# A change to a kernel

A Trainium2 kernel in raw Bass. Each change is traced through the code before it is run; then its result is given, and at the end why.

## The inputs

From the reference program:

~~~python
kernel_name = 'mk_adaln_ffn_d4_seqx_r4_4dc4d3'
~~~

The reference program's inputs, by name, type and shape:

~~~text
x: float32 [32, 64, 1024]
cond_512: float32 [32, 128]
L0_cond_weights: float32 [4, 64, 64, 3]
L0_cond_biases: float32 [4, 64]
L0_cond_mod_w: float32 [4, 64, 128]
L0_cond_mod_b: float32 [4, 64]
L0_ffn_weight: float32 [1024, 1024]
L0_ffn_bias: float32 [1024]
L1_cond_weights: float32 [4, 64, 64, 3]
L1_cond_biases: float32 [4, 64]
L1_cond_mod_w: float32 [4, 64, 128]
L1_cond_mod_b: float32 [4, 64]
L1_ffn_base_w: float32 [1024, 1024]
L1_ffn_base_b: float32 [1024]
L1_ffn_A: float32 [64, 1024]
L1_ffn_B: float32 [16, 1024, 64]
L1_ffn_router_w: float32 [16, 1024]
L2_cond_weights: float32 [4, 64, 64, 3]
L2_cond_biases: float32 [4, 64]
L2_cond_mod_w: float32 [4, 64, 128]
L2_cond_mod_b: float32 [4, 64]
L2_ffn_W_base: float32 [1024, 1024]
L2_ffn_b_base: float32 [1024]
L2_ffn_W_router: float32 [8, 1024]
L2_ffn_b_router: float32 [8]
L2_ffn_lora_A: float32 [8, 1024, 16]
L2_ffn_lora_B: float32 [8, 16, 1024]
L3_cond_weights: float32 [4, 64, 64, 3]
L3_cond_biases: float32 [4, 64]
L3_cond_mod_w: float32 [4, 64, 128]
L3_cond_mod_b: float32 [4, 64]
L3_ffn_U1: float32 [1024, 256]
L3_ffn_V1: float32 [256, 5504]
L3_ffn_U2: float32 [2752, 256]
L3_ffn_V2: float32 [256, 1024]
L3_ffn_b1: float32 [5504]
L3_ffn_b2: float32 [1024]
~~~

## The kernel

This version passes the check below. Parts that the changes do not touch are left out, as marked.

~~~python
import itertools
from contextlib import ExitStack
import numpy as np
import concourse.bass as bass
from concourse import mybir
F32 = mybir.dt.float32
F32R = mybir.dt.float32r
BF16 = mybir.dt.bfloat16
I32 = mybir.dt.int32
U32 = mybir.dt.uint32
ALU = mybir.AluOpType
ACT = mybir.ActivationFunctionType
AX_X = mybir.AxisListType.X
AX_XY = mybir.AxisListType.XY
RED = bass.bass_isa.ReduceOp
DEPTH = 4
P = 128
B = 32
C = 64
L = 1024
NP = B // 2
KB = L // P
HALF = 512
STYLE = 128
NCONV = 4
TAPS = 3
# ... lines 27 to 45 left out
        self.sem, self.n = sem, 0
# ... lines 47 to 56 left out
def by_planes(t):
    return t.rearrange("p (m s) -> p s m", s=2)
def in_planes(t):
    return t.rearrange("p (s m) -> p s m", s=2)
# ... lines 61 to 64 left out
    for ahead in (2, 1, 0):
# ... lines 66 to 70 left out
def take_edges(g, XE, p, row, one):
    planes = in_planes(row)
    carry_over(g, XE[:, bass.ds(p, 1), 0, 2:XW].rearrange("p a (m s) -> p (a s) m", s=2), planes[:, :, 0:4],
               one)
    return carry_over(g, XE[:, bass.ds(p, 1), 2, 0:XW - 2].rearrange("p a (m s) -> p (a s) m", s=2),
                      planes[:, :, HALF - 4:HALF], one)
class Constants:
    def __init__(self, tile):
        self.XE = tile("XE", [P, NP, 3, XW])
        self.ones = tile("ones", [P, 1])
        self.ident = tile("ident", [P, P])
# ... lines 82 to 88 left out
        self.c_part = [tile("c_hi", [P, CW], F32R), tile("c_lo", [P, CW], F32R)]
        self.xin = tile("xin", [P, 2, HALF])
        self.c_raw = tile("c_raw", [P, CW])
# ... lines 92 to 102 left out
def program(nc, d, xs):
    with ExitStack() as root:
        sems = {}
        def sem(name):
            if name not in sems:
                sems[name] = root.enter_context(nc.semaphore(name))
            return sems[name]
        steps = {n: Steps(sem("steps_" + n)) for n in ("dve", "pool", "act")}
        ps = root.enter_context(nc.psum_tensor("ps", [P, 8, HALF], F32))
        K = Constants(lambda name, shape, dt=F32: root.enter_context(nc.sbuf_tensor(name, shape, dt)))
        packs = packed(xs[4])
        nbuf = 0
        for layer in range(DEPTH):
            with ExitStack() as keep:
                kept = {}
                def keep_sb(name, shape, dt):
                    kept[name] = keep.enter_context(nc.sbuf_tensor(f"{name}_{layer}", shape, dt))
                if layer == 0:
                    keep_sb("H_all", [P, NP, L], F32)
                    keep_sb("wq", [P, KB, L], BF16)
                    keep_sb("hmax", [P, NP], F32)
# ... lines 124 to 129 stand in the diff
                    keep_sb("res", [P, NP, R1], F32)
                    keep_sb("b_raw", [P, AHEAD, L], F32)
                if layer == 3:
                    keep_sb("pt_hi", [P, 2, B * C], F32R)
                    keep_sb("pt_lo", [P, 2, B * C], F32R)
                    keep_sb("v1", [P, 2, 2, 2, P], F32)
                    keep_sb("v1_hi", [P, 2, 2, 2, P], F32R)
                    keep_sb("v1_lo", [P, 2, 2, 2, P], F32R)
                    keep_sb("u2", [P, 2, RANK], F32)
                    keep_sb("u2_hi", [P, 2, RANK], F32R)
                    keep_sb("u2_lo", [P, 2, RANK], F32R)
                    keep_sb("b1", [P, 2, 2 * NIB], F32)
                    keep_sb("v2", [P, 2, L], F32)
                    keep_sb("v2_hi", [P, 2, L], F32R)
# ... lines 144 to 153 stand in the diff
                    nbuf += 1
                if layer == 3:
                    gated_ffn(nc, d, xs[nbuf], xs[nbuf + 1], kept, sem, steps, ps)
                    nbuf += 1
def prepare(nc, d, x_src, packs, K, kept, sem, steps, ps):
    with ExitStack() as ctx:
        def sb(name, shape, dt=F32):
            return ctx.enter_context(nc.sbuf_tensor("p_" + name, shape, dt))
        style = sb("style", [P, B])
        mod_w = sb("mod_w", [P, DEPTH, NCONV, 2, C])
        mod_b = sb("mod_b", [P, DEPTH, NCONV])
        wT = sb("wT", [P, DEPTH, NCONV, TAPS, C])
        w1n = sb("w1n", [P, DEPTH, TAPS, C])
        sq = sb("sq", [C, DEPTH, NCONV, TAPS, C])
        wsq = sb("wsq", [C, DEPTH, NCONV, 2, C])
        S = sb("S", [P, DEPTH, NCONV, B])
        S2 = sb("S2", [P, DEPTH, NCONV, B])
        var = sb("var", [P, DEPTH, NCONV, B])
# ... lines 172 to 182 stand in the diff
            sem("p_" + s) for s in (
                "style_loaded", "wt_loaded", "rest_loaded", "style_ps", "demod_in", "demod_ps", "var_ready", "std_ready",
                "zeros_ready", "sq_ready", "c3_ready", "c3t_ps", "act_built", "dve_built", "pool_built",
                "packed_away"))
        hi0_ready = sem("p_hi0_ready")
        xnat_loaded, xpl_ready, x_loaded = sem("l0_xnat_loaded"), sem("l0_xpl_ready"), sem("l0_x_loaded")
        n_style, n_wt, n_rest = 16 * (2 + 3 * DEPTH), 16 * 2 * DEPTH, 16 * 4 * DEPTH
# ... lines 190 to 194 left out
        def _(sp):
            sp.dma_start(style[:, :], d["style"]).then_inc(style_loaded, 16)
            for l in range(DEPTH):
                w = d[f"c{l}_mod_w"].rearrange("s (i c) -> s i c", i=NCONV)
                sp.dma_start(mod_w[:, l, :, :, :],
                             w.unsqueeze(2).broadcast_to([P, NCONV, 2, C])).then_inc(style_loaded, 16)
                for rows in (lo, hi):
                    sp.dma_start(mod_b[rows, l, :], d[f"c{l}_mod_b"]).then_inc(style_loaded, 16)
            sp.dma_start(K.ident[:, :], d["ident"]).then_inc(style_loaded, 16)
            sp.dma_start(kept["xnat"][:, :], x_src[0:P, :]).then_inc(xnat_loaded, 16)
            for l in range(DEPTH):
                for rows in (lo, hi):
                    sp.dma_start(K.cbias[rows, l, :], d[f"c{l}_bias"]).then_inc(rest_loaded, 16)
            rows = x_src.rearrange("(n p) l -> p n l", p=P)
            sp.wait_ge(zeros_ready, 1)
            sp.dma_start(K.XE[:, :, 0, 2:XW], rows[:, :, 0:XW - 2]).then_inc(sem("l0_xe_loaded"), 16)
            sp.dma_start(K.XE[:, :, 2, 0:XW - 2], rows[:, :, L - XW + 2:L]).then_inc(sem("l0_xe_loaded"), 16)
            sp.wait_ge(xpl_ready, 1)
            for s in range(2):
# ... lines 214 to 219 stand in the diff
            for l in range(1, DEPTH):
                sp.dma_start(packs[l - 1], c_full[:, l, :]).then_inc(packed_away, 16)
        @block.tensor
        def _(pe):
            pe.wait_ge(style_loaded, n_style)
            for l in range(DEPTH):
# ... lines 226 to 231 left out
            for l in range(DEPTH):
# ... lines 233 to 246 left out
        def _(act):
# ... lines 248 to 287 left out
            nc.scalar.activation(K.c_part[0][:, :], c_full[:, 0, :], ACT.Copy).then_inc(hi0_ready, 1)
        @block.vector
        def _(dve):
            def step(ins):
                steps["dve"](dve, ins)
# ... lines 293 to 364 left out
        def _(pool):
            def step(ins):
                steps["pool"](pool, ins)
# ... lines 368 to 373 left out
            carry_over(g, kept["xpl"][:, :, :], by_planes(kept["xnat"][:, :]), K.ones[:, :]).then_inc(xpl_ready, 1)
# ... lines 375 to 379 left out
            step(g.tensor_scalar(down[:, 0, :, :, :], wT[:, :, 3, :, :], 0.125, 1.0, ALU.mult, ALU.mult))
            step(g.tensor_scalar(down[:, 1, :, :, :], wT[:, :, 3, :, :], 0.375, 1.0, ALU.mult, ALU.mult))
            one, three = down[:, 0], down[:, 1]
            e = [sec(C4, t, lo, 0, C) for t in range(TAPS)]
            o = [sec(C4, t, hi, 0, C) for t in range(TAPS)]
# ... lines 385 to 391 left out
            copy(o[2], one[hi, :, 2, :])
            for t in range(TAPS):
                copy(sec(C4, t + 1, both, C, P), sec(C4, t, both, 0, C))
# ... lines 395 to 400 stand in the diff
    r0 = g0 - NP
    lay = f"l{layer}_"
    with_ffn = layer in (1, 2)
    with ExitStack() as ctx:
        def sb(name, shape, dt=F32):
            return ctx.enter_context(nc.sbuf_tensor(lay + name, shape, dt))
        def sb2(name, shape):
            return [sb(name + "_hi", shape, F32R), sb(name + "_lo", shape, F32R)]
        XE, ones, ident, c_part, c_raw, xin, Z = K.XE, K.ones, K.ident, K.c_part, K.c_raw, K.xin, K.Z[:, layer]
# ... lines 410 to 412 left out
        EY = sb("EY", [P, 3, 2, B])
        Xs = sb2("x", [P, 2, HALF + 2])
        Us = sb2("u", [P, 2, HALF + 4])
        Zs = sb2("z", [P, 2, TAPS, C])
        As = [sb("a_hi", [P, 2, 6 * C], F32R), sb("a_lo", [P, 2, 4 * C], F32R)]
# ... lines 418 to 424 stand in the diff
            qv = sb("qv", [P, HALF])
            qm = sb("qm", [P, HALF])
        else:
            stage = kept["b_raw"] if layer == 1 else sb("stage", [P, SLOTS, KB * SMALL[2] if layer == 2 else L])
        if with_ffn:
            carrier = sb("carrier", [P, 3])
            bias = sb("bias", [P, L])
# ... lines 432 to 460 left out
        with ExitStack() as early:
# ... lines 462 to 473 left out
            bias_n = sb_early("bias_n", [P, L]) if with_ffn else None
# ... lines 475 to 480 left out
        if with_ffn:
            xr = sb("xr", [P, L])
# ... lines 483 to 514 left out
        zeros_ready, chi_ready, clo_ready = sem("zeros_ready"), sem("chi_ready"), sem("clo_ready")
# ... lines 516 to 526 left out
        c_loaded = sem("c_loaded")
# ... lines 528 to 534 left out
        if layer == 0:
            half_loaded, xnat_loaded, xpl_ready, xe_loaded = (sem(lay + s) for s in (
# ... lines 537 to 543 left out
        if with_ffn:
            bias_loaded, small_read, ffn_done, xr_loaded, xr_biased, xo_ready, x_stored = (sem(s) for s in (
# ... lines 546 to 550 left out
        def _(sp):
            def load_next(p, free):
                sp.wait_ge(xl_ready, free)
                load_planes(sp, xin, x_loaded, x_src, p)
            def load_natural(p):
                if not (isinstance(p, int) and p == 0):
                    sp.wait_ge(xpl_ready, p)
                sp.dma_start(xnat[:, :], x_src[bass.ds(p * P, P), :]).then_inc(xnat_loaded, 16)
            def spread(p, free):
                sp.wait_ge(xpl_ready, p + 1)
                if free is not None:
                    sp.wait_ge(xl_ready, free)
                for s in range(2):
# ... lines 564 to 569 stand in the diff
                sp.dma_start(staged(k), chunks[k][0]).then_inc(chunk_loaded[k % SLOTS], 16)
            def load_pack():
                sp.dma_start(c_raw[:, :], pack).then_inc(c_loaded, 16)
            def load_residual(p):
                sp.dma_start(xr[:, :], x_src[bass.ds(p * P, P), :]).then_inc(xr_loaded, 16)
            def store(p):
                sp.wait_ge(xo_ready, r0 + p + 1)
                sp.dma_start(x_dst[bass.ds(p * P, P), :], xr[:, :]).then_inc(x_stored, 16)
            if with_ffn:
                sp.dma_start(bias_n[:, :], d[f"ffn{layer}_bias"].partition_broadcast(P)).then_inc(bias_loaded, 16)
            if layer == 1:
                sp.dma_start(iota[:, :], d["count16"].partition_broadcast(P)).then_inc(side[4], 16)
            if layer == 2:
                sp.dma_start(rank[:, :], d["count8"].partition_broadcast(P)).then_inc(side[4], 16)
                sp.dma_start(router_bias[:, :], d["ffn2_router_bias"].partition_broadcast(P)).then_inc(side[4], 16)
            for k in range(min(2, len(chunks))):
                load_chunk(k)
            if layer == 0:
                def load_blocks(a, b):
                    for k in range(a, b):
# ... lines 590 to 595 stand in the diff
                load_natural(2)
                load_blocks(1, AHEAD_W)
                spread(2, 4)
# ... lines 599 to 606 left out
            if with_ffn:
                sp.wait_ge(clo_ready, layer)
                load_pack()
                sp.wait_ge(c_loaded, 16 * (layer + 1))
                sp.wait_ge(ey_ready, n)
                load_residual(0)
            def iteration(p, first, ahead):
                if layer == 0:
                    if not first:
                        sp.wait_ge(side[2], p)
                    sp.dma_start(stage[:, :],
                                 d["ffn0_w_halves"][bass.ds(p * P, P), :]).then_inc(half_loaded, 16)
                if with_ffn and not first:
                    store(p - 1)
                if ahead > 1 and layer == 0 and not first:
                    spread(p + 2, 2 * (g0 + p) + 4)
                    if ahead > 2:
# ... lines 624 to 629 stand in the diff
                        sp.wait_ge(xe_taken, p)
                    load_residual(p)
            if layer == 3:
                for i in range(2):
                    load_gated(sp, d, kept, sem(f"f_w_loaded{i}"), i, i, P)
                sp.dma_start(kept["b1"][:, :, :],
                             d["ffn3_b1"].rearrange("p (g n) -> p g n", g=2)).then_inc(sem("f_const_loaded"), 16)
# ... lines 637 to 642 stand in the diff
                for k in range(AHEAD):
                    sp.dma_start(kept["b_raw"][:, k, :],
                                 d["ffn1_b"][k * P:(k + 1) * P, :]).then_inc(sem("e_b_ahead"), 16)
            if layer == 2:
                sp.wait_ge(xl_ready, 2 * (g0 + NP))
                load_planes(sp, xin, x_loaded, x_dst, 0)
# ... lines 649 to 652 left out
        def _(pe):
# ... lines 654 to 729 left out
            def weights_g(p):
                pe.wait_ge(al_ready, 2 * (g0 + p) + 2)
                if with_ffn and not (isinstance(p, int) and p < 2):
                    pe.wait_ge(xo_ready, r0 + p - 1)
# ... lines 734 to 875 left out
        def _(act):
# ... lines 877 to 898 left out
            def cross_g(p):
                act.wait_ge(g_done, 2 * (g0 + p) + 2)
                wait_pos(act, gl_ready, g0 + p)
                nc.scalar.activation(g_f[0:C, :, C:HALF], ps[C:P, 5:7, 0:TAPS7], ACT.Copy).then_inc(g_crossed, 1)
                nc.scalar.activation(g_f[C:P, :, 0:TAPS7], ps[0:C, 5:7, C:HALF], ACT.Copy).then_inc(g_crossed, 1)
            def split_g(p):
                act.wait_ge(g_summed, g0 + p + 1)
                nc.scalar.activation(Gs[0][:, :, :], g_f[:, :, :], ACT.Copy).then_inc(gh_ready, 1)
            def read_h(p, h):
                act.wait_ge(m_done, 2 * (g0 + p) + h + 1)
                nc.scalar.activation(hs[:, h, :], ps[:, 3 + h, :], ACT.Identity,
                                     bias=EY[:, 1, 0, bass.ds(h * NP + p, 1)],
                                     scale=dem3e[:, bass.ds(h * NP + p, 1)]).then_inc(hs_ready, 1)
            def split_h(p):
# ... lines 913 to 917 left out
                nc.scalar.activation(dst.rearrange("p k (h c) -> p h k c", h=2),
                                     ps[:, 3:5, :].rearrange("p h (k c) -> p h k c", c=C),
                                     ACT.Copy).then_inc(hh_ready, 1)
            def chunk(k):
                act.wait_ge(chunk_loaded[k % SLOTS], 16 * loads_of(k))
                nc.scalar.activation(chunks[k][1][0], staged(k), ACT.Copy).then_inc(chunk_hi, 1)
            def tail(p):
# ... lines 925 to 928 left out
                if layer == 2:
                    act.wait_ge(side[1], side0[1] + p + 1)
                    nc.scalar.activation(gsp[0][:, :], ps[:, 7, 3 * P:4 * P], ACT.Copy).then_inc(side[2], 1)
                if layer == 3:
                    act.wait_ge(small_done, r0 + p + 1)
                    nc.scalar.activation(pr[:, :], ps[:, 7, 0:RANK], ACT.Copy).then_inc(side[0], 1)
            def tail_p(p):
                act.wait_ge(side[1], side0[1] + p + 1)
                nc.scalar.activation(kept["pt_hi"][:, :, bass.ds(p * P, P)],
                                     ps[:, 7, 2 * P:4 * P].rearrange("p (r t) -> p r t", r=2),
                                     ACT.Copy).then_inc(side[2], 1)
            def next_weights():
                act.wait_ge(c_loaded, 16 * (layer + 1))
                act.wait_ge(c0_done, 2 * (g0 + NP))
                nc.scalar.activation(c_part[0][:, :], c_raw[:, :], ACT.Copy).then_inc(chi_ready, 1)
# ... lines 944 to 958 left out
            def quantise(i):
                act.wait_ge(half_loaded, 16 * (i + 1))
                act.wait_ge(side[3], i + 1)
                nc.scalar.activation(qv[:, :], stage[:, :], ACT.Copy, scale=wr[:, :]).then_inc(side[2], 1)
# ... lines 963 to 987 left out
            def iteration(p, first, ahead):
                if first:
                    first_pair()
                    return
# ... lines 992 to 997 stand in the diff
                    quantise(p - 1)
                read_h(p, 0)
                if ahead:
# ... lines 1001 to 1004 left out
                if ahead:
# ... lines 1006 to 1009 left out
                if ahead:
# ... lines 1011 to 1020 left out
            if layer == 3:
                act.wait_ge(sem("f_w_loaded0"), 48)
                nc.scalar.activation(kept["v1_hi"][:, 0, :, :, :].rearrange("p r g i -> p (r g) i"),
                                     kept["v1"][:, 0, :, :, :].rearrange("p r g i -> p (r g) i"),
                                     ACT.Copy).then_inc(sem("f_w_hi"), 1)
                nc.scalar.activation(kept["u2_hi"][:, 0, :], kept["u2"][:, 0, :], ACT.Copy).then_inc(sem("f_w_hi"), 1)
                tail_p(NP - 1)
        @block.vector
        def _(dve):
            def step(ins):
                steps["dve"](dve, ins)
# ... lines 1032 to 1035 left out
            def split_x(p):
                for h in range(2):
                    dve.wait_ge(xh_ready, 2 * (g0 + p) + h + 1)
                    v.scalar_tensor_tensor(Xs[1][:, h, 1:HALF + 1], xin[:, h, :], column(s_x, p, h),
                                           Xs[0][:, h, 1:HALF + 1].bitcast(F32), ALU.mult,
                                           ALU.subtract).then_inc(xl_ready, 1)
            def split_z(p):
                for h in range(2):
                    dve.wait_ge(zh_ready, 2 * (g0 + p) + h + 1)
                    v.scalar_tensor_tensor(Zs[1][:, h, :, :].rearrange("p k c -> p (k c)"),
                                           Z[:, :, :].rearrange("p k c -> p (k c)"), column(s_v, p, h),
                                           Zs[0][:, h, :, :].rearrange("p k c -> p (k c)").bitcast(F32), ALU.mult,
                                           ALU.subtract).then_inc(zl_ready, 1)
            def read_a(p):
                dve.wait_ge(ah_ready, 2 * (g0 + p) + 2)
                for h in range(2):
                    v.scalar_tensor_tensor(As[1][:, h, :], ps[:, 2, h * 4 * C:(h + 1) * 4 * C], column(s_p, p, h),
                                           As[0][:, h, C:5 * C].bitcast(F32), ALU.mult, ALU.subtract).then_inc(al_ready, 1)
            def read_u(p, h):
                dve.wait_ge(uh_ready, 2 * (g0 + p) + h + 1)
                v.scalar_tensor_tensor(Us[1][:, h, 1:HALF + 1], ps[:, h, :], column(s_u, p, h),
                                       Us[0][:, h, 1:HALF + 1].bitcast(F32), ALU.mult,
                                       ALU.subtract).then_inc(ul_ready, 1)
# ... lines 1059 to 1061 left out
            def split_g(p):
                dve.wait_ge(gh_ready, g0 + p + 1)
                v.tensor_tensor(Gs[1][:, :, :], g_f[:, :, :], Gs[0][:, :, :].bitcast(F32),
                                ALU.subtract).then_inc(gl_ready, 1)
            def split_h(p):
                dve.wait_ge(hh_ready, g0 + p + 1)
                if layer > 0:
                    parts = [hsp[i][:, :, :].rearrange("p k (h c) -> p k h c", h=2) for i in range(2)]
                    v.tensor_tensor(parts[1], ps[:, 3:5, :].rearrange("p h (k c) -> p k h c", c=C),
                                    parts[0].bitcast(F32), ALU.subtract).then_inc(hl_ready, 1)
# ... lines 1072 to 1075 left out
            def next_weights():
                dve.wait_ge(chi_ready, layer + 1)
                v.tensor_tensor(c_part[1][:, :], c_raw[:, :], c_part[0][:, :].bitcast(F32),
                                ALU.subtract).then_inc(clo_ready, 1)
            todo = iter(range(POOL_CHUNKS, len(chunks)))
            def some_chunks(count):
                for k in itertools.islice(todo, count):
                    dve.wait_ge(chunk_hi, ch0 + k + 1)
                    v.tensor_tensor(chunks[k][1][1], staged(k), chunks[k][1][0].bitcast(F32),
                                    ALU.subtract).then_inc(lo_by_dve, 1)
# ... lines 1086 to 1154 left out
            def tail(p):
# ... lines 1156 to 1187 left out
                if layer == 2:
# ... lines 1189 to 1215 left out
                    v.tensor_tensor(gsp[1][:, :], ps[:, 7, 3 * P:4 * P], gsp[0][:, :].bitcast(F32),
                                    ALU.subtract).then_inc(side[3], 1)
                    dve.wait_ge(side[3], side0[3] + p + 1)
                    v.tensor_copy(tau[:, 0:1], tau[:, 0:1]).then_inc(small_read, 1)
                if with_ffn:
                    dve.wait_ge(ffn_done, r0 + p + 1)
                    dve.wait_ge(xr_biased, r0 + p + 1)
                    x2 = xr[:, :].rearrange("p (s c m) -> p s c m", s=2, c=2)
                    v.tensor_tensor(x2, ps[:, 5:7, :].rearrange("p c (m s) -> p s c m", s=2), x2, ALU.add).then_inc(xo_ready, 1)
            def tail_p(p):
                dve.wait_ge(side[2], side0[2] + p + 1)
                cols = bass.ds(p * P, P)
                v.tensor_tensor(kept["pt_lo"][:, :, cols],
                                ps[:, 7, 2 * P:4 * P].rearrange("p (r t) -> p r t", r=2),
                                kept["pt_hi"][:, :, cols].bitcast(F32), ALU.subtract).then_inc(side[3], 1)
# ... lines 1231 to 1235 left out
            def quantise(i):
# ... lines 1237 to 1246 left out
                v.tensor_tensor(dst.rearrange("p a m -> p (a m)"), qv[:, :], qm[:, :],
                                ALU.subtract).then_inc(side[3], 1)
            def first_pair():
# ... lines 1250 to 1261 left out
                if layer == 0:
                    dve.wait_ge(side[0], KB)
                    v.tensor_reduce(qm[:, 0:1], wamax[:, :], AX_X, ALU.max).then_inc(side[4], 1)
# ... lines 1265 to 1278 left out
            def iteration(p, first, ahead):
# ... lines 1280 to 1282 left out
                if ahead:
                    read_a(p + 1)
                    split_x(p + 1)
                if ahead > 1:
# ... lines 1287 to 1292 stand in the diff
                        split_g(p + 1)
                if layer == 3:
                    tail_p(p - 1)
                if ahead:
                    read_u(p + 1, 0)
                split_h(p)
                if ahead:
# ... lines 1300 to 1302 left out
                elif with_ffn:
                    next_weights()
# ... lines 1305 to 1309 left out
            if layer == 3:
                dve.wait_ge(sem("f_w_hi"), 1)
                v.tensor_tensor(kept["v1_lo"][:, 0, :, :, :].rearrange("p r g i -> p (r g) i"),
                                kept["v1"][:, 0, :, :, :].rearrange("p r g i -> p (r g) i"),
                                kept["v1_hi"][:, 0, :, :, :].rearrange("p r g i -> p (r g) i").bitcast(F32),
                                ALU.subtract).then_inc(sem("f_w_lo"), 1)
                dve.wait_ge(sem("f_w_hi"), 2)
                v.tensor_tensor(kept["u2_lo"][:, 0, :], kept["u2"][:, 0, :], kept["u2_hi"][:, 0, :].bitcast(F32),
                                ALU.subtract).then_inc(sem("f_w_lo"), 1)
                tail_p(NP - 1)
        @block.gpsimd
        def _(pool):
            def step(ins):
                steps["pool"](pool, ins)
# ... lines 1324 to 1330 left out
            for t in Us:
                step(g.memset(t[:, :, 0:1].bitcast(F32), 0.0))
                last = g.memset(t[:, :, HALF + 1:HALF + 4].bitcast(F32), 0.0)
# ... lines 1334 to 1339 left out
            step(g.memset(ve_f[:, :, :], 0.0))
            g.memset(EY[:, :, :, :], 0.0).then_inc(zeros_ready, 1)
            if layer == 0:
# ... lines 1343 to 1357 stand in the diff
            pool.wait_ge(ey_ready, n)
            def patch(p):
                for h in range(2):
                    pool.wait_ge(hs_ready, 2 * (g0 + p) + h + 1)
                    carry_over(g, hs[:, h, :].rearrange("p (a b) -> p a b", b=2)[:, 0:HALF // 2:HALF // 2 - 1, :],
                               EY[:, 0:3:2, :, bass.ds(h * NP + p, 1)].rearrange("p s m a -> p s (m a)"),
                               ones[:, :]).then_inc(hs_patched, 1)
            def iteration(p, first, ahead):
# ... lines 1366 to 1371 stand in the diff
                if layer == 2:
# ... lines 1373 to 1379 stand in the diff
            return ctx.enter_context(nc.sbuf_tensor("q_" + name, shape, dt))
        amax = sb("amax", [P, 2])
        inv = sb("inv", [P, 3])
# ... lines 1383 to 1398 stand in the diff
        def turns(eng, body):
            body(0, 0, True)
            body(1, 1, True)
            with eng.Fori(1, NP // 2) as j:
                for s in range(2):
# ... lines 1404 to 1412 stand in the diff
            load(0, 0)
            load(1, 1)
            with sp.Fori(0, NP // 2 - 1) as j:
# ... lines 1416 to 1419 left out
            load_planes(sp, K.xin, sem("x_loaded"), x_dst, 0)
            store(NP - 2, 0)
            store(NP - 1, 1)
            for s in range(2):
# ... lines 1424 to 1450 stand in the diff
                    act.wait_ge(quant_ready, p - 1)
                nc.scalar.activation(value[:, s, :].unsqueeze(1), H_all[:, bass.ds(p, 1), :], ACT.Copy,
                                     scale=inv[:, 1:2]).then_inc(value_ready, 1)
            turns(act, body)
        @block.vector
# ... lines 1456 to 1465 stand in the diff
            dve.wait_ge(inv_ready, 1)
            def quantise(p, s, first):
                dve.wait_ge(value_ready, p + 1)
                v.tensor_scalar(magic[:, s, :].bitcast(I32), value[:, s, :].bitcast(I32), 0x7F800000, None,
                                ALU.bitwise_and).then_inc(mask_ready, 1)
                dve.wait_ge(mask_ready, p + 1)
                v.tensor_scalar(magic[:, s, :], magic[:, s, :], 2.0 ** -6, 1.5 * 2 ** 20, ALU.max,
                                ALU.mult).then_inc(magic_ready, 1)
                dve.wait_ge(magic_ready, p + 1)
                v.tensor_tensor(value[:, s, :], value[:, s, :], magic[:, s, :], ALU.add).then_inc(sum_ready, 1)
                dve.wait_ge(sum_ready, p + 1)
                if not first:
                    dve.wait_ge(mm_done, p - 1)
                v.tensor_tensor(quant[:, s, :, :].rearrange("p k t -> p (k t)"), value[:, s, :],
# ... lines 1480 to 1492 stand in the diff
            finish(0, 0, True)
            quantise(2, 0, False)
            finish(1, 1, True)
            with dve.Fori(1, NP // 2 - 1) as j:
# ... lines 1497 to 1500 left out
            quantise(NP - 1, 1, False)
            finish(NP - 2, 0, False)
# ... lines 1503 to 1508 stand in the diff
                    pe.wait_ge(xo_ready, p - 1)
                for k in range(KB):
                    for o in range(2):
                        mm = nc.tensor.matmul(ps[:, 2 * s + o, :], quant[:, s, k, :],
                                              wq[:, k, o * HALF:(o + 1) * HALF],
                                              start=(k == 0), stop=(k == KB - 1))
                mm.then_inc(mm_done, 1)
            turns(pe, body)
def expert_delta(nc, d, x_src, x_dst, K, kept, sem, steps, ps):
    comb, res = kept["comb"], kept["res"]
    with ExitStack() as ctx:
        def sb(name, shape, dt=F32):
            return ctx.enter_context(nc.sbuf_tensor("e_" + name, shape, dt))
        ident = K.ident
# ... lines 1523 to 1526 left out
        xr = sb("xr", [P, 2, L])
        xo = sb("xo", [P, 2, L])
        b_dram = d["ffn1_b"].rearrange("(k p) o -> k p o", p=P)
        (b_hi, b_lo, g_ready, t_done, gh_ready, gl_ready, mm_done, xo_ready, edges_taken) = (
            sem("e_" + s) for s in ("b_hi", "b_lo", "g_ready", "t_done", "gh_ready", "gl_ready",
                                    "mm_done", "xo_ready", "edges_taken"))
        loaded, xr_loaded, stored = ([sem(f"e_{n}{s}") for s in range(2)] for n in (
# ... lines 1534 to 1538 left out
        def _(sp):
            def load(p, s):
                sp.dma_start(xr[:, s, :], x_src[bass.ds(p * P, P), :]).then_inc(xr_loaded[s], 16)
            def store(p, s):
                sp.wait_ge(xo_ready, p + 1)
                sp.dma_start(x_dst[bass.ds(p * P, P), :], xo[:, s, :]).then_inc(stored[s], 16)
# ... lines 1545 to 1553 left out
            load_planes(sp, K.xin, sem("x_loaded"), x_dst, 0)
# ... lines 1555 to 1559 left out
        def _(pe):
# ... lines 1561 to 1569 left out
            def product(p, s, first):
                pe.wait_ge(gl_ready, p + 1)
                if not first:
                    pe.wait_ge(xo_ready, p - 1)
# ... lines 1574 to 1680 left out
def gated_ffn(nc, d, x_src, x_dst, kept, sem, steps, ps):
    pt = [kept["pt_hi"], kept["pt_lo"]]
    T = B * C // 2
    NT = T // P
    with ExitStack() as ctx:
        def sb(name, shape, dt=F32):
            return ctx.enter_context(nc.sbuf_tensor("f_" + name, shape, dt))
        v1, u2, b1, v2 = (kept[n] for n in ("v1", "u2", "b1", "v2"))
        v1sp, u2sp, v2sp = ([kept[n + "_hi"], kept[n + "_lo"]] for n in ("v1", "u2", "v2"))
        bias_n = sb("bias_n", [P, L])
        bias = sb("bias", [P, L])
# ... lines 1692 to 1695 left out
        xr = sb("xr", [P, NT, L])
        xo = sb("xo", [P, 2, L])
# ... lines 1698 to 1705 left out
        xr_loaded = [sem(f"f_xr_loaded{k}") for k in range(NT // 2)]
# ... lines 1707 to 1742 left out
        def _(pe):
            for half in range(2):
# ... lines 1745 to 1774 left out
                def body(i, n, s, first, short):
                    for g in range(2):
                        gate_up(n, s, g, short)
                        if not first:
                            project(i - 1, n - 1, 1 - s, g, False)
# ... lines 1780 to 1799 left out
        def _(act):
# ... lines 1801 to 1813 left out
            def silu(i, n, g, m):
                act.wait_ge(gu_done, 2 * n + g + 1)
                nc.scalar.activation(gate[0:m, g, :], ps[0:m, 2 * g, :], ACT.Silu,
                                     bias=b1[0:m, 0, bass.ds(2 * i + g, 1)]).then_inc(silu_ready, 1)
# ... lines 1818 to 1824 left out
            for half in range(2):
                def body(i, n, s, first, short):
                    m = rows_of(short)
                    next_short = isinstance(i, int) and i == NIB - 2
                    silu(i, n, 0, m)
                    if not short:
                        split_v1(n + 1, 1 - s, next_short)
                    act_hi(n, 0, m)
                    silu(i, n, 1, m)
                    act_hi(n, 1, m)
                    if not short:
                        split_u2(n + 1, 1 - s, next_short)
# ... lines 1837 to 1847 left out
        def _(dve):
# ... lines 1849 to 1870 left out
            for half in range(2):
                def body(i, n, s, first, short):
                    m = rows_of(short)
                    next_short = isinstance(i, int) and i == NIB - 2
                    multiply(i, n, 0, m)
                    if not short:
                        split_v1(n + 1, 1 - s, next_short)
                    multiply(i, n, 1, m)
                    if not short:
                        split_u2(n + 1, 1 - s, next_short)
# ... lines 1881 to 1900 left out
        def _(pool):
# ... lines 1902 to 1904 left out
            for half in range(2):
                def body(i, n, s, first, short):
                    m = rows_of(short)
                    for g in range(2):
                        pool.wait_ge(ah_ready, 2 * n + g + 1)
                        nc.gpsimd.tensor_tensor(asp[1][0:m, g, :], prod[0:m, g, :],
                                                asp[0][0:m, g, :].bitcast(F32),
                                                ALU.subtract).then_inc(al_ready, 1)
# ... lines 1913 to 1952 left out
def kernel(**inputs):
# ... lines 1954 to 1961 left out
    xs = [d["x"]]
    for i in range(n_buf - 1):
        xs.append(nc.dram_tensor(f"x_{i + 1}", (B * C, L), F32, kind="Internal").ap())
    xs.append(nc.dram_tensor("out", (B * C, L), F32, kind="ExternalOutput").ap())
# ... lines 1966 to 1968 left out
~~~

## The check

Each version is built for the chip and then run in the instruction-level simulator with its race detector on. The run must end, and the outputs must be finite and agree with the reference within bounds. A version can fail by a data race, a semaphore race, a deadlock, NaN or inf, wrong values, a read of memory that it has not written, or a refusal by the build. The simulator fills memory that was never written with NaN and refuses most reads of bytes that still belong to an earlier tile. The race detector takes semaphore waits and drains, with what follows from them, as order. Queue order serves between TensorE's matmuls and transposes, except in the row-tile case below; on another engine it does not order a compute instruction's write after an earlier compute instruction's read, whatever the distance. It also counts as data races, when nothing orders them, two engines on one PSUM bank and 32-partition quadrant, reads included; two matmuls from different row tiles of one tiling mode into one bank and quadrant; and two Pool instructions in which different Q7 cores both read or both write the same 16 partitions, the cores being counted from each operand's start partition. A wait on an engine's compute instruction covers its earlier compute instructions. Most reads of SBUF or PSUM bytes last written under another tensor's name are refused, padding included.

## Change 1, to the kernel above

~~~diff
--- before.py
+++ after.py
@@ -124,6 +124,8 @@
                     keep_sb("w_inv", [P, 1], F32)
                     keep_sb("xnat", [P, L], F32)
                     keep_sb("xpl", [P, 2, HALF], F32)
+                    keep_sb("bias", [P, 2, HALF], F32)
+                    keep_sb("xb", [P, 2, HALF], F32)
                     prepare(nc, d, xs[0], packs, K, kept, sem, steps, ps)
                 if layer == 1:
                     keep_sb("comb", [P, NP, E1], F32)
@@ -144,10 +146,10 @@
                     keep_sb("v2_lo", [P, 2, L], F32R)
                 writes_x = layer in (1, 2)
                 pack = packs[layer] if layer < 3 else None
-                conv_phase(nc, layer, d, xs[nbuf], xs[nbuf + 1] if writes_x else None, pack, K, kept, sem, steps, ps)
+                conv_phase(nc, layer, d, xs[nbuf], xs[nbuf + 1] if writes_x or layer == 0 else None, pack, K, kept, sem, steps, ps)
                 nbuf += writes_x
                 if layer == 0:
-                    fp8_ffn(nc, d, xs[nbuf], xs[nbuf + 1], K, kept, sem, steps, ps)
+                    fp8_ffn(nc, xs[nbuf + 1], K, kept, sem, steps, ps)
                     nbuf += 1
                 if layer == 1:
                     expert_delta(nc, d, xs[nbuf], xs[nbuf + 1], K, kept, sem, steps, ps)
@@ -172,11 +174,10 @@
         std = sb("std", [P, DEPTH, NCONV, B])
         dem = sb("dem", [P, DEPTH, NCONV, B])
         tmp = sb("tmp", [P, DEPTH, NCONV, B])
-        upn = sb("upn", [P, 2, DEPTH, TAPS, C])
-        upt = sb("upt", [P, 2, DEPTH, TAPS, C])
-        down = sb("down", [P, 2, DEPTH, TAPS, C])
         mark = sb("mark", [P, 1])
         H_flat = kept["H_all"][:, :, :].rearrange("p n l -> p (n l)")
+        upn, upt, down = (H_flat[:, i * 2 * DEPTH * TAPS * C:(i + 1) * 2 * DEPTH * TAPS * C].rearrange(
+            "p (f l k c) -> p f l k c", f=2, l=DEPTH, k=TAPS) for i in range(3))
         c_full = H_flat[:, NP * L - DEPTH * CW:NP * L].rearrange("p (l c) -> p l c", l=DEPTH)
         (style_loaded, wt_loaded, rest_loaded, style_ps, demod_in, demod_ps, var_ready, std_ready, zeros_ready, sq_ready,
          c3_ready, c3t_ps, act_built, dve_built, pool_built, packed_away) = (
@@ -214,6 +215,8 @@
                 for h in range(2):
                     sp.dma_start(K.xin[s * C:s * C + C, h, :],
                                  kept["xpl"][h * C:h * C + C, s, :]).then_inc(x_loaded, 16)
+            sp.dma_start(kept["xb"][:, :, :].rearrange("p s m -> p (s m)"),
+                         d["ffn0_bias"].partition_broadcast(P)).then_inc(sem("l0_bias_loaded"), 16)
             sp.wait_ge(act_built, 1)
             sp.wait_ge(dve_built, 1)
             sp.wait_ge(pool_built, 1)
@@ -395,6 +398,12 @@
             for t in range(TAPS - 1):
                 copy(K.Z[:, :, TAPS - 1 - t, :], sec(C4, t, both, 0, C))
             g.tensor_copy(K.Z[:, :, 0, :], sec(C4, TAPS - 1, both, 0, C)).then_inc(pool_built, 1)
+            pool.wait_ge(sem("l0_bias_loaded"), 16)
+            step(g.tensor_copy(kept["bias"][:, :, :],
+                               by_planes(kept["xb"][:, :, :].rearrange("p s m -> p (s m)"))))
+            pool.wait_ge(xpl_ready, 1)
+            g.tensor_tensor(kept["xb"][:, :, :], kept["xpl"][:, :, :], kept["bias"][:, :, :],
+                            ALU.add).then_inc(sem("l0_xb_ready"), 1)
 def conv_phase(nc, layer, d, x_src, x_dst, pack, K, kept, sem, steps, ps):
     g0 = NP * layer
     n = layer + 1
@@ -418,7 +427,8 @@
         Gs = sb2("g", [P, 2, HALF])
         g_f = sb("g_f", [P, 2, HALF])
         if layer == 0:
-            xnat, xpl = kept["xnat"], kept["xpl"]
+            xnat, xpl, xb = kept["xnat"], kept["xpl"], kept["xb"]
+            xb_ready, xb_stored = sem("l0_xb_ready"), sem("l0_xb_stored")
             stage = sb("stage", [P, HALF])
             wamax = sb("wamax", [P, KB])
             wr = sb("wr", [P, 1])
@@ -564,6 +574,10 @@
                     for h in range(2):
                         sp.dma_start(xin[s * C:s * C + C, h, :],
                                      xpl[h * C:h * C + C, s, :]).then_inc(x_loaded, 16)
+            def store_biased(p):
+                sp.wait_ge(xb_ready, p + 1)
+                sp.dma_start(x_dst[bass.ds(p * P, P), :],
+                             xb[:, :, :].rearrange("p s m -> p (s m)")).then_inc(xb_stored, 16)
             def load_chunk(k):
                 if k >= SLOTS:
                     wait_lo(sp, k - SLOTS)
@@ -590,6 +604,7 @@
                         if k >= AHEAD_W:
                             sp.wait_ge(side[0], k - AHEAD_W + 1)
                         sp.dma_start(whole_block(k), w0_dram[k]).then_inc(block_loaded[k % AHEAD_W], 16)
+                store_biased(0)
                 load_natural(1)
                 load_blocks(0, 1)
                 spread(1, 2)
@@ -624,6 +639,8 @@
                         load_natural(p + 3)
                 elif ahead > 1 and layer > 0:
                     load_next(p + 2, 2 * (g0 + p) + 4)
+                if layer == 0 and ahead:
+                    store_biased(p + 1)
                 if with_ffn and not first:
                     sp.wait_ge(x_stored, 16 * (r0 + p))
                     if layer == 2:
@@ -637,6 +654,8 @@
                 sp.dma_start(kept["v2"][:, :, :],
                              d["ffn3_v2"].rearrange("(r p) o -> p r o", p=P)).then_inc(sem("f_const_loaded"), 16)
             over_pairs(sp, iteration)
+            if layer == 0:
+                sp.wait_ge(xb_stored, 16 * NP)
             if layer == 1:
                 for k in range(len(chunks) - SLOTS, len(chunks)):
                     wait_lo(sp, k)
@@ -992,6 +1011,8 @@
                 if ahead:
                     read_a(p + 1)
                     split_x(p + 1)
+                elif layer == 0:
+                    next_weights()
                 if ahead > 1:
                     split_z(p + 2)
                 if layer == 0:
@@ -1287,6 +1308,8 @@
                     split_z(p + 2)
                 if layer == 0:
                     quantise(p - 1)
+                    if not ahead:
+                        next_weights()
                 if ahead:
                     sum_g(p + 1)
                     if layer == 0:
@@ -1343,15 +1366,21 @@
                 def planes(p):
                     pool.wait_ge(xnat_loaded, 16 * (p + 1))
                     wait_pos(pool, x_loaded, x_dmas * p)
+                    pool.wait_ge(xb_ready, p)
                     carry_over(g, xpl[:, :, :], by_planes(xnat[:, :]), ones[:, :]).then_inc(xpl_ready, 1)
+                def biased(p):
+                    pool.wait_ge(xpl_ready, p + 1)
+                    pool.wait_ge(xb_stored, 16 * p)
+                    g.tensor_tensor(xb[:, :, :], xpl[:, :, :], kept["bias"][:, :, :], ALU.add).then_inc(xb_ready, 1)
                 planes(1)
+                biased(1)
                 planes(2)
             def chunk(k):
                 pool.wait_ge(chunk_hi, ch0 + k + 1)
                 g.tensor_tensor(chunks[k][1][1], staged(k), chunks[k][1][0].bitcast(F32),
                                 ALU.subtract).then_inc(lo_by_pool, 1)
             if with_ffn:
-                pool.wait_ge(bias_loaded, 16 * n)
+                pool.wait_ge(bias_loaded, 16 * layer)
                 step(g.tensor_copy(in_planes(bias[:, :]), by_planes(bias_n[:, :])))
             for k in range(min(POOL_CHUNKS, len(chunks))):
                 chunk(k)
@@ -1366,6 +1395,8 @@
                 if layer == 0 and ahead > 1 and not first:
                     planes(p + 2)
                 patch(p)
+                if layer == 0 and ahead > 1:
+                    biased(p + 2)
                 if with_ffn:
                     pool.wait_ge(xr_loaded, 16 * (r0 + p + 1))
                     g.tensor_tensor(xr[:, :], xr[:, :], bias[:, :], ALU.add).then_inc(xr_biased, 1)
@@ -1373,7 +1404,7 @@
                     pool.wait_ge(xo_ready, r0 + p + 1)
                     take_edges(g, XE, p, xr[:, :], ones[:, :]).then_inc(xe_taken, 1)
             over_pairs(pool, iteration)
-def fp8_ffn(nc, d, x_src, x_dst, K, kept, sem, steps, ps):
+def fp8_ffn(nc, x_dst, K, kept, sem, steps, ps):
     H_all, wq, hmax, w_inv = (kept[n] for n in ("H_all", "wq", "hmax", "w_inv"))
     with ExitStack() as ctx:
         def sb(name, shape, dt=F32):
@@ -1383,16 +1414,13 @@
         value = sb("value", [P, 2, L])
         magic = sb("magic", [P, 2, L])
         quant = sb("quant", [P, 2, KB, P], BF16)
-        bias_n = sb("bias_n", [P, L])
-        bias = sb("bias", [P, L])
         xr = sb("xr", [P, 2, L])
-        xb = sb("xb", [P, 2, L])
         xo = sb("xo", [P, 2, L])
-        names = ("bias_loaded", "amax_part", "amax_all", "inv_ready", "value_ready", "mask_ready", "magic_ready",
+        names = ("amax_part", "amax_all", "inv_ready", "value_ready", "mask_ready", "magic_ready",
                  "sum_ready", "quant_ready", "q_mm_done", "q_xo_ready")
-        (bias_loaded, amax_part, amax_all, inv_ready, value_ready, mask_ready, magic_ready, sum_ready,
+        (amax_part, amax_all, inv_ready, value_ready, mask_ready, magic_ready, sum_ready,
          quant_ready, mm_done, xo_ready) = (sem(s) for s in names)
-        xr_biased, bias_ready, edges_taken = sem("q_xr_biased"), sem("q_bias_ready"), sem("q_edges_taken")
+        edges_taken = sem("q_edges_taken")
         xr_loaded = [sem(f"q_xr_loaded{s}") for s in range(2)]
         stored = [sem(f"q_stored{s}") for s in range(2)]
         block = ctx.enter_context(nc.Block())
@@ -1404,9 +1432,8 @@
                     body(2 * j + s, s, False)
         @block.sync
         def _(sp):
-            sp.dma_start(bias_n[:, :], d["ffn0_bias"].partition_broadcast(P)).then_inc(bias_loaded, 16)
             def load(p, s):
-                sp.dma_start(xr[:, s, :], x_src[bass.ds(p * P, P), :]).then_inc(xr_loaded[s], 16)
+                sp.dma_start(xr[:, s, :], x_dst[bass.ds(p * P, P), :]).then_inc(xr_loaded[s], 16)
             def store(p, s):
                 sp.wait_ge(xo_ready, p + 1)
                 sp.dma_start(x_dst[bass.ds(p * P, P), :], xo[:, s, :]).then_inc(stored[s], 16)
@@ -1424,27 +1451,12 @@
                 sp.wait_ge(stored[s], 8 * NP)
         @block.gpsimd
         def _(pool):
-            pool.wait_ge(amax_part, 1)
-            nc.gpsimd.partition_all_reduce(amax[:, 1:2], amax[:, 0:1], P, RED.max).then_inc(amax_all, 1)
-            pool.wait_ge(bias_loaded, 16)
-            nc.gpsimd.tensor_copy(in_planes(bias[:, :]), by_planes(bias_n[:, :])).then_inc(bias_ready, 1)
-            pool.wait_ge(bias_ready, 1)
-            def take(p, s):
-                pool.wait_ge(xo_ready, p + 1)
-                take_edges(nc.gpsimd, K.XE, p, xo[:, s, :], K.ones[:, :]).then_inc(edges_taken, 1)
-            def body(p, s, first):
-                if not first:
-                    take(p - 2, s)
-                pool.wait_ge(xr_loaded[s], 8 * (p - s) + 16)
-                nc.gpsimd.tensor_tensor(in_planes(xb[:, s, :]), by_planes(xr[:, s, :]), in_planes(bias[:, :]),
-                                        ALU.add).then_inc(xr_biased, 1)
-            turns(pool, body)
-            take(NP - 2, 0)
-            take(NP - 1, 1)
+            with pool.Fori(0, NP // 2) as j:
+                for s in range(2):
+                    pool.wait_ge(xo_ready, 2 * j + s + 1)
+                    take_edges(nc.gpsimd, K.XE, 2 * j + s, xo[:, s, :], K.ones[:, :]).then_inc(edges_taken, 1)
         @block.scalar
         def _(act):
-            act.wait_ge(sem("c_loaded"), 16)
-            nc.scalar.activation(K.c_part[0][:, :], K.c_raw[:, :], ACT.Copy).then_inc(sem("chi_ready"), 1)
             act.wait_ge(inv_ready, 1)
             def body(p, s, first):
                 if not first:
@@ -1456,10 +1468,8 @@
         def _(dve):
             v = nc.vector
             v.tensor_reduce(amax[:, 0:1], hmax[:, :], AX_X, ALU.max).then_inc(amax_part, 1)
-            dve.wait_ge(sem("chi_ready"), 1)
-            v.tensor_tensor(K.c_part[1][:, :], K.c_raw[:, :], K.c_part[0][:, :].bitcast(F32),
-                            ALU.subtract).then_inc(sem("clo_ready"), 1)
             dve.wait_ge(amax_all, 1)
+            steps["dve"](dve, v.tensor_reduce(amax[:, 1:2], ps[:, 7, 0:P], AX_X, ALU.max))
             steps["dve"](dve, v.tensor_scalar(inv[:, 0:1], amax[:, 1:2], 1e-12, 1.0 / FP8_MAX, ALU.max, ALU.mult))
             steps["dve"](dve, v.reciprocal(inv[:, 1:2], inv[:, 0:1]))
             v.tensor_tensor(inv[:, 2:3], inv[:, 0:1], w_inv[:, :], ALU.mult).then_inc(inv_ready, 1)
@@ -1480,13 +1490,13 @@
                                 magic[:, s, :], ALU.subtract).then_inc(quant_ready, 1)
             def finish(p, s, first):
                 dve.wait_ge(mm_done, p + 1)
-                dve.wait_ge(xr_biased, p + 1)
+                dve.wait_ge(xr_loaded[s], 8 * (p - s) + 16)
                 if not first:
                     dve.wait_ge(stored[s], 8 * (p - s))
                     dve.wait_ge(edges_taken, p - 1)
                 v.scalar_tensor_tensor(xo[:, s, :].rearrange("p (t c m) -> p t c m", t=2, c=2),
                                        ps[:, 2 * s:2 * s + 2, :].rearrange("p c (m t) -> p t c m", t=2),
-                                       inv[:, 2:3], xb[:, s, :].rearrange("p (t c m) -> p t c m", t=2, c=2),
+                                       inv[:, 2:3], xr[:, s, :].rearrange("p (t c m) -> p t c m", t=2, c=2),
                                        ALU.mult, ALU.add).then_inc(xo_ready, 1)
             quantise(0, 0, True)
             quantise(1, 1, True)
@@ -1503,6 +1513,9 @@
             finish(NP - 1, 1, False)
         @block.tensor
         def _(pe):
+            pe.wait_ge(amax_part, 1)
+            nc.tensor.transpose(ps[:, 7, 0:P], amax[:, 0:1].broadcast_to([P, P]),
+                                K.ident[:, :]).then_inc(amax_all, 1)
             def body(p, s, first):
                 pe.wait_ge(quant_ready, p + 1)
                 if not first:
~~~

### Trace

1. Hunks in order.
- Layer 0 keeps `bias` and `xb`, each [P,2,512] F32.
- `conv_phase` gets `xs[1]` as `x_dst` in layer 0, and `fp8_ffn` loses `x_src` and `d`.
- In `prepare`, `upn/upt/down` become views of `H_flat`. The bias is loaded into `xb`, copied by planes to `bias`, then `xb = xpl + bias` with `l0_xb_ready`.
- The conv SP gains `store_biased`, and the conv Pool gains `biased` and a wait in `planes`.
- `next_weights` runs in layer 0 on ACT and DVE and leaves fp8.
- The `bias_loaded` wait becomes `16 * layer`.
- fp8 loses the Pool bias add, loads `xr` from `x_dst`, shortens the Pool loop, and finds the maximum with a PE transpose into bank 7 and a DVE reduce.

2. Views in `H_flat`. Each is 2*4*3*64 = 1536 elements, so three cover 0..4607 of 16384. `c_full` starts at 16384 - 4*CW. Overlap needs CW above 2944; CW is in a left-out line. The inner sizes multiply to 1536, so the rearrange is legal, and `down[:, 0]` and `one[hi, :, 2, :]` index an AP as before. The tensor name is H_all for both writes and reads. H_all's real data comes only in `conv_phase`, after the prepare block.

3. Space. Prepare loses 3*6144 = 18432 B and gains 8192 B. The fp8 phase loses 16384 B (`bias_n`, `bias`, `xb`) and gains 8192 B. Conv layer 0 gains 8192 B; its total cannot be formed, since several allocations are left out. That stays an open risk.

4. Prepare, bias. SP puts the bias DMA after the spread of pair 0, waiting on nothing that Pool does after `pool_built`. Pool waits `l0_bias_loaded` 16, copies natural to planes into `bias` through `step`, waits `xpl_ready` 1, then overwrites `xb`. Is the overwrite ordered after the copy's read? `step` passes the instruction to `steps["pool"]` together with the engine; its body is left out, but it is the same device that orders `one` and `three` from `down`. Then `l0_xb_ready` = 1.

5. Conv start, layer 0. SP: `store_biased(0)` waits `xb_ready` 1 and stores. `load_natural(1)` waits `xpl_ready` 1. `spread(1, 2)` waits `xpl_ready` 2. Pool: `planes(1)` waits `xnat_loaded` 32, the spread of pair 0 and `xb_ready` 1, so `biased(0)` has read `xpl`; it gives `xpl_ready` 2. `biased(1)` waits `xpl_ready` 2 and `xb_stored` 16, and gives `xb_ready` 2. `planes(2)` waits `xb_ready` 2 and gives 3, which frees `spread(2, 4)`. No cycle here.

6. Loop trips. p=0: Pool patches, then `biased(2)` waits `xb_stored` 32; SP's trip 0 has `store_biased(1)`, which needs `xb_ready` 2, already present. That gives `xb_ready` 3.
Middle p=6: SP `spread(8, ...)` needs `xpl_ready` 9 from `planes(8)`. That needs `xb_ready` 8 from `biased(7)` in Pool's trip 5, which needs `store_biased(6)` in SP's trip 5. Then `store_biased(7)` needs `xb_ready` 8. Pool `biased(8)` waits `xb_stored` 128, stores 0..7, all issued by then.
p=13: `biased(15)` waits 240 and gives `xb_ready` 16. p=14: `ahead` is 1, `store_biased(15)` waits 16. p=15 stores nothing. Sixteen stores match `xb_stored` 256.

7. Can an increment of a later store satisfy an earlier wait? Store p cannot be issued before `biased(p)`, which itself waits for all p earlier stores. At most one store is in flight, so the shared semaphore is unambiguous, the concern the Trainium skill (DMA: Bandwidth & Descriptors) raises for two DMAs on one semaphore.

8. Pool hazards. `xpl` write then read: `xpl_ready` p+1. `xpl` read then next write: `xb_ready` p. `xb` write after the DMA's read: `xb_stored`. The SP spread only reads `xpl`, alongside another read. Every pair carries a wait.

9. Moved weight split. ACT at p=15 waits `c_loaded` 16 and `c0_done` 32, then writes `c_part[0]`. DVE waits `chi_ready` 1 and writes `c_part[1]`. Is c0 of pair 15 finished without ACT's trip 15? The two `read_u` calls for pair 15 are in trip 14, so c0 of pair 15 is consumed there. ACT then does `quantise(14)`; DVE does its `quantise(14)` first and then waits `chi_ready`, already posted by ACT. No crossing.
Who loads `c_raw` in layer 0? fp8 never had `pack`, yet waited `c_loaded` 16, so a layer-0 load exists in conv's left-out lines. If it stood behind `over_pairs(sp, ...)`, SP's trip 15 wait on `side[2]` 15 would close a cycle with ACT's `next_weights`. The deciding line is left out, either before the loop (599 to 606) or after it. A load before the loop clears it.

10. Counts. `chi_ready` and `clo_ready` each reach 1 in layer 0, as layer 1's `clo_ready >= layer` wants. In layer 1 the first `bias_loaded` increment is now conv's own: 16 = 16*1; layer 2: 32. Both fit.

11. fp8 data. The row stored is `xpl + bias` in plane order; `xr` is loaded flat, so `finish` reads the (t c m) view that `xb` had. The sum `x + bias` is unchanged. `nbuf` is 0 through conv, so both phases name `xs[1]`. SP waited all stores with 256 before the conv block ended. Store of row block p follows `xo_ready` p+1, which follows the wait on `xr_loaded`, so the in-place DRAM reuse is ordered.

12. `xr` slot reuse. The load loop (1416 to 1419) is left out, but it cannot name the deleted `xr_biased`. Ordering by `store`'s `xo_ready` now covers DVE's read of `xr` directly, provided the store precedes the load of p+2, the only ordering source printed.

13. Pool in fp8. Trip j, s waits `xo_ready` 2j+s+1 and posts `edges_taken`. `finish(p)` waits p-1, meaning edges of p-2 are taken before `xo[:, s]` is rewritten. Sixteen takes, 0..15.

14. The maximum. The transpose gives out[i,j] = amax[j] in every partition; the free-axis max is the global max. F32 input and output match; the output is 128 columns of bank 7. The product uses banks 0 to 3. DVE waits `amax_all` 1 before reading, and `steps["dve"]` orders the following scalar op. PE reads only column 0 of `amax`, while DVE writes column 1. A zero step along the free dimension is an ordinary element step, with dim 0 stepping one row as the Trainium skill (SBUF — State Buffer) asks. `finish` takes one PSUM tensor and one SBUF tensor, which is legal.

15. Weighing. No fault was traced. Open are the 8 KiB in conv layer 0, CW, and the position of the `c_raw` load. The riskiest new access is Pool's rewrite of `xb` while SP stores it, closed by `pool.wait_ge(xb_stored, 16 * p)`. The forecast is that the version should pass.

Verdict before the run: it passes the check (chance of passing: 80 in 100).

### Result

The version passed the check. It also gave the right result on a Trainium2 chip.

## Why change 1 passed

A near version deadlocked:

~~~text
DeadlockException: Deadlock detected!
simulate(): machine quiescent with 36 timeline(s) still parked — deadlock:
  core 0 I-1972: parked on SemWait { wait: SyncWait { sync_type: semaphore, id: 198, ant_name: Some("lo_by_pool"), wait_mode: sem_ge_imm, wait_value: Some(1), wait_reg: None }, receive_overhead_ns: 0 }
  core 0 I-2230: parked on SemWait { wait: SyncWait { sync_type: semaphore, id: 156, ant_name: Some("hs_patched"), wait_mode: sem_ge_imm, wait_value: Some(33), wait_reg: None }, receive_overhead_ns: 29 }
[cut]
~~~

From that version to this one:

~~~diff
--- before.py
+++ after.py
@@ -1381,5 +1381,5 @@
                                 ALU.subtract).then_inc(lo_by_pool, 1)
             if with_ffn:
-                pool.wait_ge(bias_loaded, 16 * n)
+                pool.wait_ge(bias_loaded, 16 * layer)
                 step(g.tensor_copy(in_planes(bias[:, :]), by_planes(bias_n[:, :])))
             for k in range(min(POOL_CHUNKS, len(chunks))):
~~~

The easiest place to break is a semaphore whose early increments came from a removed block. `fp8_ffn` used to load `bias_n` with `.then_inc(bias_loaded, 16)` on the name `bias_loaded`, the name that `conv_phase` takes in layers 1 and 2. The change deletes that DMA; the new layer-0 load increments `l0_bias_loaded`, another semaphore. So `bias_loaded` now reaches 16 in layer 1 and 32 in layer 2, and `pool.wait_ge(bias_loaded, 16 * layer)` asks for exactly these.

The near version kept `16 * n`, with `n = layer + 1`. In layer 1 Pool then waits for 32 and only 16 ever arrives. That wait stands before `chunk(k)` and `patch(p)`. The message fits both: `lo_by_pool` is awaited at 1, its first increment, and `hs_patched` at 33. Sixteen pairs of two halves give 32 in layer 0, so 33 is the first patch of layer 1. The excerpt does not print Pool's own parked wait, but the one differing line names it. The deciding rule is in the code: a threshold must not exceed the increments that can arrive before that wait is passed.

The new stores of `xb` also hold. `biased(p)` waits `xb_stored` at `16 * p`, so at most one store is in flight, and `planes(p)` waits `xb_ready` at `p`.

The trace in hindsight. The forecast was right. Step 10 decided it: it recounted `bias_loaded` as 16 in layer 1 and 32 in layer 2, which is what the near version missed, though it did not rank this as the main risk. Steps 5 to 8 close the `xb` and `xpl` hand-over.



Step 4 rested on the unseen body of `Steps`, step 9 on the unseen place of the layer-0 `c_raw` load, and step 12 on the unseen load loop. The result settles the doubts left open in steps 2, 3 and 9: `c_full` does not spoil the views, the 8192 bytes fit in layer 0, and the `c_raw` load closes no cycle.

To carry over. When a change removes a block that increments a semaphore shared by name across phases, recount the total at every later wait on that name and check that each threshold dropped by the removed amount.
